# A change to a kernel

A Trainium2 kernel in raw Bass. Each change is traced through the code before it is run; then its result is given, and at the end why.

## The inputs

From the reference program:

~~~python
kernel_name = 'mk_seq_preln_d2_jaxref_r4_a28b4e'
~~~

The reference program's inputs, by name, type and shape:

~~~text
L0_attn_x: float32 [8, 512, 256]
L0_attn_Wqkv: float32 [768, 256]
L0_attn_bqkv: float32 [768]
L0_attn_Wproj: float32 [256, 256]
L0_attn_bproj: float32 [256]
L0_ffn_gate_w: float32 [256, 8]
L0_ffn_w1: float32 [8, 256, 1024]
L0_ffn_b1: float32 [8, 1024]
L0_ffn_w2: float32 [8, 1024, 256]
L0_ffn_b2: float32 [8, 256]
L1_attn_W_Q: float32 [16, 256, 1]
L1_attn_W_K: float32 [16, 256, 1]
L1_attn_W_V: float32 [16, 256, 64]
L1_attn_W_O: float32 [256, 64, 16]
L1_attn_ln1_w: float32 [256]
L1_attn_ln1_b: float32 [256]
L1_attn_ln2_w: float32 [256]
L1_attn_ln2_b: float32 [256]
L1_attn_W1: float32 [256, 1024]
L1_attn_b1: float32 [1024]
L1_attn_W2: float32 [1024, 256]
L1_attn_b2: float32 [256]
L1_ffn_router_w: float32 [256, 64]
L1_ffn_router_b: float32 [64]
L1_ffn_w1: float32 [64, 256, 64]
L1_ffn_b1: float32 [64, 64]
L1_ffn_w2: float32 [64, 64, 256]
L1_ffn_b2: float32 [64, 256]
L1_ffn_sw1: float32 [2, 256, 512]
L1_ffn_sb1: float32 [2, 512]
L1_ffn_sw2: float32 [2, 512, 256]
L1_ffn_sb2: float32 [2, 256]
~~~

## The kernel

This version passes the check below. Parts that the changes do not touch are left out, as marked.

~~~python
from contextlib import ExitStack
import numpy as np
import concourse.bass as bass
from concourse import mybir
F32 = mybir.dt.float32
F32R = mybir.dt.float32r
BF16 = mybir.dt.bfloat16
I32 = mybir.dt.int32
U32 = mybir.dt.uint32
ALU = mybir.AluOpType
ACT = mybir.ActivationFunctionType
AX = mybir.AxisListType
P = 128
B, S, D = 8, 512, 256
TOKENS = B * S
NT = TOKENS // P
# ... lines 17 to 25 left out
        self.sem = ctx.enter_context(nc.semaphore(name))
        self.name, self.per_turn, self.base, self.n = name, per_turn, base, 0
    def tick(self, amount=1):
        self.n += amount
        return amount
    def at(self, count, turn=None):
        return (0 if turn is None else turn * self.per_turn) + (self.base + count)
# ... lines 33 to 50 left out
def attention0_phase(nc, g, t):
    W3 = 3 * D
    with ExitStack() as ctx:
        def sb(name, shape, dt=F32):
            return ctx.enter_context(nc.sbuf_tensor("a0_" + name, shape, dt))
        def ps(name, shape=(P, 512), dt=F32):
            return ctx.enter_context(nc.psum_tensor("a0_" + name, list(shape), dt))
# ... lines 58 to 77 left out
        QUAD = 32
# ... lines 79 to 96 left out
        ring = [ps(f"ring{k}", (P, 2 * S)) for k in range(3)]
        pT = ps("pT")
        pO = ps("pO")
# ... lines 100 to 182 left out
        def _(sp):
# ... lines 184 to 188 left out
            for dst, src in (
                (w_raw, t["wqkv"].rearrange("(c p) n -> p c n", p=P)),
                (g.ident[:, :], t["ident"][:, :]),
                (wp_raw, t["wproj"].rearrange("(c p) n -> p c n", p=P)),
            ):
                sp.dma_start(dst, src).then_inc(loaded.sem, loaded.tick(16))
            for dst, src in (
# ... lines 196 to 199 left out
            ):
                sp.dma_start(dst, src).then_inc(rest_loaded.sem, rest_loaded.tick(16))
            load_x(1)
            for j in range(2):
                rows = slice(j * HALF, (j + 1) * HALF)
                for u in range(2):
                    cut = slice(u * HALF, (u + 1) * HALF)
                    sp.dma_start(const_raw[rows, 0, u, :], t["ident"][cut, :]).then_inc(const_loaded.sem, const_loaded.tick(16))
# ... lines 208 to 218 left out
            for rows, start in (("sorted_x", TOKENS), ("sorted_y", 0)):
                for at in range(start, BLOCKS * SLOT_TOKENS, TOKENS):
                    size = min(TOKENS, BLOCKS * SLOT_TOKENS - at)
                    dst, src = (t[name][a:a + size, :].rearrange("(p r) d -> p (r d)", p=P)
                                for name, a in ((rows, at), ("sorted_x", 0)))
                    sp.dma_start(dst, src).then_inc(spread_zeros.sem, spread_zeros.tick(16))
# ... lines 225 to 260 left out
        def _(dve):
# ... lines 262 to 294 left out
            def constants():
                dve.tensor_tensor(wp_lo[:, :, :], wp_raw, wp_hi[:, :, :], ALU.subtract).then_inc(w_split.sem, w_split.tick())
                assert w_split.n == SPLITS
                dve.tensor_copy(ident_r[:, :], g.ident[:, :]).then_inc(const_split.sem, const_split.tick())
# ... lines 299 to 350 left out
            def body(s, m, before, more):
# ... lines 352 to 355 left out
                for what, r in ORDER:
                    k = PLACE.get((what, r), 0) % 3
                    if not before and what == "a2":
# ... lines 359 to 362 left out
                        elif r == B - 2:
# ... lines 364 to 444 left out
        def _(pe):
# ... lines 446 to 450 left out
            def transpose_tokens(s, k):
                pe.wait_ge(xn_ready.sem, xn_ready.at(TB, s))
                for c in range(KC):
                    for n in range(TB):
                        last = pe.transpose(ring[k][:, c * S + n * P:c * S + (n + 1) * P], xn[:, n, c * P:(c + 1) * P],
                                            g.ident[:, :])
# ... lines 457 to 465 left out
            def transpose_att(s, k):
                pe.wait_ge(heads_taken.sem, heads_taken.at(PAIRS // 2, s))
                for c in range(KC):
                    for n in range(TB):
                        src = att[:, n, :, :].rearrange("p h d -> p (h d)")[:, c * P:(c + 1) * P]
                        last = pe.transpose(ring[k][:, c * S + n * P:c * S + (n + 1) * P], src, g.ident[:, :])
# ... lines 472 to 510 left out
            def body(s, m, before, more):
                pe.wait_ge(stacked.sem, stacked.at(2 * TB, s))
                absent = (() if before else ("t", "y")) + (() if more else ("x", "p"))
                for what, r in ORDER:
                    if what in absent:
                        continue
                    if (what, r) in PLACE:
# ... lines 518 to 524 left out
                        elif before:
                            wait_taken(*RINGED[held], s - 1)
                    if (what, r) in TURNED:
# ... lines 528 to 530 left out
                        elif before:
# ... lines 532 to 534 left out
                    elif what == "p":
                        project(s + 1, r, k)
                    elif what == "t":
                        transpose_att(s - 1, k)
                    elif what == "y":
                        project_att(s - 1, k)
                    elif what == "qk":
# ... lines 542 to 546 left out
                    elif what == "m":
# ... lines 548 to 552 left out
                    elif what in ("a0", "a1", "a2"):
# ... lines 554 to 566 left out
                    elif what in ("b0", "b1", "b2"):
# ... lines 568 to 580 left out
                    elif what in ("v0", "v1", "v2", "v3"):
                        group, sblk = r // 2, int(what[1])
                        if sblk == 0:
# ... lines 584 to 586 left out
                            elif before:
# ... lines 588 to 596 left out
                    elif what == "o":
                        pe.wait_ge(heads_out.sem, heads_out.at(r // 2 + 1, s))
                        for n in range(TB):
                            last = pe.transpose(pT[:, n * P:(n + 1) * P], heads_T[:, n * P:(n + 1) * P], g.ident[:, :])
# ... lines 601 to 608 left out
SLOT_TOKENS = 256
# ... lines 610 to 615 left out
def route0_phase(nc, g, t):
    with ExitStack() as ctx:
        def sb(name, shape, dt=F32):
            return ctx.enter_context(nc.sbuf_tensor("r0_" + name, shape, dt))
        def sig(name):
            return Signal(ctx, nc, "r0_" + name)
        GROUPS, GT = B // 2, 2 * TB
# ... lines 623 to 636 left out
        both = sb("both", [P, GT, E0], BF16)
# ... lines 638 to 658 left out
        def _(sp):
            for dst, src in (
# ... lines 661 to 664 left out
            ):
                sp.dma_start(dst, src).then_inc(loaded.sem, loaded.tick(16))
        @block.gpsimd
        def _(pool):
# ... lines 669 to 672 left out
            def scatter(q):
                for k in range(2):
                    pool.wait_ge(rows_ready.sem, rows_ready.at(2 * q + k + 1))
                    for n in tiles_of(q):
                        pool.indirect_dma_start(
                            out=t["sorted_x"][:, :], out_offset=bass.IndirectOffsetOnAxis(ap=g.row[k][:, n:n + 1], axis=0),
# ... lines 679 to 689 left out
        def _(dve):
# ... lines 691 to 718 left out
            def choose(q):
# ... lines 720 to 751 left out
                dve.tensor_tensor(both[:, :, :], pick[0][:, :, :], pick[1][:, :, :], ALU.add).then_inc(picked.sem, picked.tick())
            def place(q):
# ... lines 754 to 759 left out
                for k in range(2):
# ... lines 761 to 765 left out
                    dve.tensor_copy(g.row[k][:, cut], row_f[:, :]).then_inc(rows_ready.sem, rows_ready.tick())
# ... lines 767 to 856 left out
        def _(pe):
            def turn(q):
                for j in range(2):
# ... lines 860 to 862 left out
                    for c in range(KC):
                        for n in range(TB):
                            last = pe.transpose(yT_ps[j][:, c * S + n * P:c * S + (n + 1) * P],
                                                g.y[:, q * GT + j * TB + n, c * P:(c + 1) * P], g.ident[:, :])
# ... lines 867 to 877 left out
            def by_tokens(q):
                if q:
                    pe.wait_ge(logits_taken.sem, logits_taken.at(q))
                for j in range(2):
                    pe.wait_ge(experts_out.sem, experts_out.at(2 * q + j + 1))
                    for n in range(TB):
                        last = pe.matmul(lg_ps[:, (j * TB + n) * E0:(j * TB + n + 1) * E0], lgT[j][:, n * P:(n + 1) * P],
                                         g.ident[0:E0, 0:E0], start=True, stop=True)
                last.then_inc(logits_done.sem, logits_done.tick())
            def find_ranks(q):
# ... lines 888 to 890 left out
                pe.matmul(rank_ps[:, 0:GT * E0], tri[:, :], both[:, :, :].rearrange("p n e -> p (n e)"), start=True, stop=False)
                for n in range(GT - 1):
                    pe.matmul(rank_ps[:, (n + 1) * E0:GT * E0].rearrange("p (n e) -> p n e", e=E0), ones[:, :],
                              both[:, n:n + 1, :].broadcast_to([P, GT - 1 - n, E0]), start=False, stop=(n == GT - 2))
                for n in range(GT):
                    last = pe.matmul(count_ps, ones[:, :], both[:, n, :], start=(n == 0), stop=(n == GT - 1))
# ... lines 897 to 907 left out
def experts0_phase(nc, g, t):
    with ExitStack() as ctx:
        def sb(name, shape, dt=F32):
            return ctx.enter_context(nc.sbuf_tensor("e0_" + name, shape, dt))
# ... lines 912 to 923 left out
        h_ps = ctx.enter_context(nc.psum_tensor("e0_h_ps", [P, FC0 * SLOT_TOKENS], F32))
# ... lines 925 to 956 left out
        def transpose_x(pe, kn):
            for c in range(KC):
                for n in range(ST):
                    at = c * SLOT_TOKENS + n * P
                    last = pe.transpose(x_ps[:, at:at + P], xs[kn][:, n, c * P:(c + 1) * P], g.ident[:, :])
# ... lines 962 to 964 left out
        def _(sp):
            load(sp, 0, 0, lambda what: None)
            with sp.Fori(0, TURNS) as i:
                for k in range(2):
                    def free(what):
                        if what == "x":
                            sp.wait_ge(x_transposed.sem, x_transposed.at(k, i))
                        elif what == "w1":
                            sp.wait_ge(w1_split.sem, w1_split.at(3 * k, i))
                        elif what == "w2":
# ... lines 975 to 1051 left out
        def _(act):
# ... lines 1053 to 1056 left out
            def slot(k, i, more):
# ... lines 1058 to 1062 left out
                for b in range(BANKS):
                    act.wait_ge(h_done.sem, h_done.at(k * BANKS + b + 1, i))
                    act.wait_ge(h_lo.sem, h_lo.at((k - 1) * BANKS + b + 1, i))
                    for f in range(PER_BANK * b, PER_BANK * (b + 1)):
                        at = f * SLOT_TOKENS
                        act.activation(h[:, f, :], h_ps[:, at:at + SLOT_TOKENS], ACT.Gelu,
                                       bias=b1[k][:, f:f + 1]).then_inc(h_ready.sem, h_ready.tick())
# ... lines 1070 to 1088 left out
        def _(pe):
            pe.wait_ge(x_loaded.sem, x_loaded.at(0))
            transpose_x(pe, 0)
            def slot(k, i, more):
                pe.wait_ge(x_lo.sem, x_lo.at(k, i))
                for b in range(BANKS):
# ... lines 1095 to 1098 left out
                    for f in range(PER_BANK * b, PER_BANK * (b + 1)):
# ... lines 1100 to 1102 left out
                        for m, (l, r) in enumerate(ops):
                            last = pe.matmul(h_ps[:, at:at + SLOT_TOKENS], l, r, start=(m == 0), stop=(m == len(ops) - 1))
# ... lines 1105 to 1128 left out
HC = HD1 // P
# ... lines 1130 to 1132 left out
def attention1_phase(nc, g, t):
    with ExitStack() as ctx:
        def sb(name, shape, dt=F32):
            return ctx.enter_context(nc.sbuf_tensor("a1_" + name, shape, dt))
        def ps(name):
            return ctx.enter_context(nc.psum_tensor("a1_" + name, [P, S], F32))
        def sig(name, per_turn=0, base=0):
            return Signal(ctx, nc, "a1_" + name, per_turn, base)
        QUAD = 32
        ROWS = QUAD + H1
        parts = lambda name, shape: [sb(f"{name}_{part}", shape, F32R) for part in ("hi", "lo")]
        wqk, wv, wo = parts("wqk", [P, KC, 2, ROWS]), parts("wv", [P, KC, HD1]), parts("wo", [P, HC, D])
        w1, w2 = parts("w1", [P, KC, F1]), parts("w2", [P, FC1, D])
        scale1, shift1, scale2, shift2 = (sb(n_, [P, KC]) for n_ in ("scale1", "shift1", "scale2", "shift2"))
        b1 = sb("b1", [P, FC1])
        phase = sb("phase", [P, 1])
        both = sb("both", [P, ROWS])
        ones, floor = sb("ones", [P, 1]), sb("floor", [P, 1])
        KEYS, QUERIES = 2, 3
        keys = [sb(f"keys{k}", [P, 2, S]) for k in range(KEYS)]
        rows_store = nc.dram_tensor("rows_store", [2, 4, H1, S], F32, kind="Internal").ap()
        nothing, two_rows = sb("nothing", [P, P], F32R), sb("two_rows", [P, P], F32R)
        b2_raw, b2_rows = sb("b2_raw", [1, D]), sb("b2_rows", [P, 2, D], F32R)
        stats, mv = sb("stats", [P, 2 * TB, 6]), sb("mv", [P, NT, 2])
        var, inverse, newton, half, three_halves = (sb(n_, [P, 2, NT]) for n_ in ("var", "inverse", "newton", "half", "three_halves"))
        rstd, twice = inverse[:, 0, :], inverse[:, 1, :]
        minus, centre, centre2 = sb("minus", [P, NT]), sb("centre", [P, NT]), sb("centre2", [P, TB])
        stats2, mv2 = sb("stats2", [P, TB, 6]), sb("mv2", [P, TB, 2])
        var2, rstd2, newton2, half2 = (sb(n_, [P, TB]) for n_ in ("var2", "rstd2", "newton2", "half2"))
        mixed = sb("mixed", [P, TB, D])
        zn = sb("zn", [P, TB, D])
        yT = sb("yT", [P, KC, S])
        front_T = [parts(f"frontT{m}", [P, KC, S]) for m in range(2)]
        trig = sb("trig", [ROWS, 2, S])
        run, den = sb("run", [P, S]), sb("den", [ROWS, S])
        values_heads, running_hidden = sb("values_heads", [P, 4, S]), sb("running_hidden", [P, 4, S])
        heads = [values_heads[:, 2 + m, :] for m in range(2)]
        zf = values_heads[:, 0:2, :].rearrange("p a (b d) -> p (a b) d", d=D)
        hidden = [running_hidden[:, 2 + m, :] for m in range(2)]
        queries = [sb(f"queries{k}", [P, 2, S]) for k in range(QUERIES - 1)] + [running_hidden[:, 0:2, :]]
        weighted = sb("weighted", [P, 2, 2, S])
        with ExitStack() as early:
            arrived = [early.enter_context(nc.sbuf_tensor("a1_arrived_" + n_, [P, 4 * S], F32)) for n_ in ("wo", "w1", "w2")]
# ... lines 1176 to 1182 stand in the diff
        loaded, piece_hi, split = sig("loaded"), sig("piece_hi"), sig("split")
        staged = [sig(f"staged{k}") for k in range(3)]
        SET_UP = 13
        stat_step, seeded, refined = sig("stat_step", 2 * TB + 3, SET_UP), sig("seeded", 3), sig("refined", 12)
        centred = sig("centred", 2)
        znF, trF, yF_full, yF_hi, yF_lo = sig("znF", TB), sig("trF", KC), sig("yF_full", KC), sig("yF_hi", KC), sig("yF_lo", KC)
        angles, tanhs, trig_ready = sig("angles", 2), sig("tanhs", 2), sig("trig_ready", 1)
        front_step, den_done, den_taken, rows_ready = sig("front_step", 3), sig("den_done", 1), sig(
                "den_taken", 1), sig("rows_ready", 1)
        rows_stored = sig("rows_stored", 64)
        keys_landed = [sig(f"keys_landed{k}") for k in range(KEYS)]
        queries_landed = [sig(f"queries_landed{k}") for k in range(QUERIES)]
        v_done = sig("v_done", HC)
        weighted_ready, scanned, turned = sig("weighted_ready", 2 * HC), sig("scanned", 2 * HC), sig("turned", 2 * HC)
        heads_ready, heads_hi, heads_lo, wo_done = (sig(n_, HC) for n_ in ("heads_ready", "heads_hi", "heads_lo", "wo_done"))
        mixed_ready, back_step, seeded2, refined2 = sig("mixed_ready", TB), sig("back_step", 2 * TB + 3), sig("seeded2",
                3), sig("refined2", 12)
        x_plus = sig("x_plus", TB)
        znB, trB, yB_full, yB_hi, yB_lo = sig("znB", TB), sig("trB", KC), sig("yB_full", KC), sig("yB_hi", KC), sig("yB_lo", KC)
        up_done, hid_ready, hid_hi, hid_lo, down_done = (sig(n_, FC1) for n_ in ("up_done", "hid_ready", "hid_hi", "hid_lo",
                "down_done"))
        added = sig("added", TB, 1)
        block = ctx.enter_context(nc.Block())
        RING = TB
        got = lambda n, k: (zn, mixed)[k][:, n, :]
# ... lines 1208 to 1212 left out
        BIG = ((wqk, "wqk", KC, 2 * ROWS), (wv, "wv", KC, HD1), (wo, "wo", HC, D),
               (w1, "w1_1", KC, F1), (w2, "w2_1", FC1, D))
        part_of = lambda m, k: BIG[m][0][k][:, :, :, :].rearrange("p c q r -> p c (q r)") if BIG[m][0] is wqk else BIG[m][0][k][:, :, :]
        CHUNKS, BACK = B * HC, HC + 4
        STAGES = CHUNKS + BACK + 3
        live = lambda s: 0 <= s < B
        @block.sync
        def _(sp):
            for dst, src in (
                (scale1[:, :], t["ln1_w"][:, :]), (shift1[:, :], t["ln1_b"][:, :]),
                (scale2[:, :], t["ln2_w"][:, :]), (shift2[:, :], t["ln2_b"][:, :]),
                (b1[:, :], t["b1_1"][:, :]), (b2_raw[:, :], t["b2_1"].unsqueeze(0)),
                (both[:, :], t["both"][:, :]), (phase[:, :], t["phase"][:, :]),
            ):
                sp.dma_start(dst, src).then_inc(loaded.sem, loaded.tick(16))
            for m, (_, name, c, n) in enumerate(BIG):
                sp.dma_start(raw(m, c, n), t[name].rearrange("(c p) n -> p c n", p=P)).then_inc(staged[STAGED[m][0]].sem, 16)
            def store_rows(s, m):
                sp.wait_ge(rows_ready.sem, rows_ready.at(1, s))
                for j in range(2):
                    rows = slice(j * QUAD, j * QUAD + H1)
                    sp.dma_start(rows_store[m, j], trig[rows, 1, :]).then_inc(rows_stored.sem, rows_stored.tick(16))
                    sp.dma_start(rows_store[m, 2 + j], den[rows, :]).then_inc(rows_stored.sem, rows_stored.tick(16))
                sp.wait_ge(rows_stored.sem, rows_stored.at(64, s))
            def spread_keys(n):
                m, c, k = n // HC % 2, n % HC, n % KEYS
                for e in range(2):
                    row = rows_store[m, 0:2, 2 * c + e, :].unsqueeze(0).broadcast_to([DH1, 2, S])
                    sp.dma_start(keys[k][e * DH1:(e + 1) * DH1, :, :], row).then_inc(keys_landed[k].sem, 16)
            def spread_queries(n):
                m, c, k = n // HC % 2, n % HC, n % QUERIES
                for e in range(2):
                    row = rows_store[m, 2:4, 2 * c + e, :].unsqueeze(0).broadcast_to([DH1, 2, S])
                    sp.dma_start(queries[k][e * DH1:(e + 1) * DH1, :, :], row).then_inc(queries_landed[k].sem, 16)
# ... lines 1247 to 1255 left out
            for n in range(STAGES):
                s, c = n // HC, n % HC
                if c == 6 and live(s + 1):
                    store_rows(s + 1, (s + 1) % 2)
                if n + KEYS < CHUNKS:
                    sp.wait_ge(weighted_ready.sem, weighted_ready.at(2 * (n + 1)))
                    spread_keys(n + KEYS)
                for at in (() if c == 5 else (n - 1, n) if c == 6 else (n,)):
                    if at + QUERIES < CHUNKS:
                        sp.wait_ge(turned.sem, turned.at(2 * (at + 1)))
                        spread_queries(at + QUERIES)
                if c == 6 and live(s - 2):
# ... lines 1268 to 1270 left out
        def _(pool):
            def gather(s, tiles):
                for n in tiles:
                    if s >= 4:
                        pool.wait_ge(trB.sem, trB.at(KC, s - 4))
                        pool.wait_ge(x_plus.sem, x_plus.at(TB, s - 4))
                    elif s:
                        pool.wait_ge(combined.sem, combined.at(4 * (n // 2 + 1), s - 1))
                    for k in range(2):
                        row = s * TB + n
                        pool.indirect_dma_start(
                            out=got(n, k), out_offset=None, in_=t["sorted_y"][:, :],
                            in_offset=bass.IndirectOffsetOnAxis(ap=g.row[k][:, row:row + 1],
# ... lines 1284 to 1306 left out
            for n in range(STAGES):
                s, c, done, u = n // HC, n % HC, n - 1, n - BACK
                if 0 <= done < CHUNKS:
# ... lines 1310 to 1317 left out
                if 0 <= u < CHUNKS:
# ... lines 1319 to 1321 left out
                if c == 1 and live(s - 1):
                    refine(s - 1)
                if c == 1 and s >= 1 and live(s + 2):
                    refine_front(s + 2)
                if c == 2 and live(s - 1):
                    residual(s - 1)
                if c == 4 and live(s + 3):
                    gather(s + 3, range(2))
                if c == 5 and live(s + 3):
                    gather(s + 3, range(2, TB))
        @block.vector
        def _(dve):
            dve.memset(three_halves[:, :, :], 1.5).then_inc(stat_step.sem)
            dve.memset(ones[:, :], 1.0).then_inc(stat_step.sem)
            dve.memset(floor[:, :], COS_EPS).then_inc(stat_step.sem)
            dve.memset(newton[:, :, :], 0.0).then_inc(added.sem, added.base)
            dve.memset(run[:, :], 0.0).then_inc(stat_step.sem)
# ... lines 1339 to 1390 left out
            def front(s, m, at):
                if at in ("low0", "low1"):
                    c = int(at[3])
                    dve.wait_ge(yF_hi.sem, yF_hi.at(c + 1, s))
                    dve.tensor_tensor(front_T[m][1][:, c, :], yT[:, c, :], front_T[m][0][:, c, :],
                                      ALU.subtract).then_inc(yF_lo.sem, yF_lo.tick())
                if at == "keys":
                    dve.wait_ge(trig_ready.sem, trig_ready.at(1, s))
                    dve.tensor_tensor_scan(run[0:ROWS, :], ones[0:ROWS, :].broadcast_to([ROWS, S]), trig[:, 1, :], 0.0,
                                           ALU.mult, ALU.add).then_inc(front_step.sem)
                    dve.wait_ge(front_step.sem, front_step.at(1, s))
                    dve.tensor_tensor(run[0:ROWS, :], trig[:, 0, :], run[0:ROWS, :], ALU.mult).then_inc(front_step.sem)
                if at == "queries":
                    dve.wait_ge(den_taken.sem, den_taken.at(1, s))
                    dve.reciprocal(den[:, :], den[:, :]).then_inc(front_step.sem)
                    dve.wait_ge(front_step.sem, front_step.at(3, s))
                    dve.tensor_tensor(den[:, :], trig[:, 0, :], den[:, :], ALU.mult).then_inc(rows_ready.sem, rows_ready.tick())
            def back(s, at):
# ... lines 1409 to 1417 left out
                        dve.bn_stats(stats2[:, n, :], mixed[:, n, :]).then_inc(back_step.sem, back_step.tick())
                    dve.wait_ge(back_step.sem, back_step.at(TB, s))
                    dve.tensor_copy(half2[:, 0:1], stats2[:, 0, 0:1]).then_inc(back_step.sem, back_step.tick())
                    for n in range(TB):
                        dve.bn_aggr(mv2[:, n, :], stats2[:, n, :]).then_inc(back_step.sem, back_step.tick())
                    dve.wait_ge(back_step.sem, back_step.at(2 * TB + 1, s))
                    dve.tensor_scalar(var2[:, :], mv2[:, :, 1], EPS, None, ALU.add).then_inc(back_step.sem, back_step.tick())
                    dve.wait_ge(back_step.sem, back_step.at(2 * TB + 2, s))
                    dve.tensor_scalar(half2[:, :], var2[:, :], 0.5, None, ALU.mult).then_inc(seeded2.sem, seeded2.tick())
                    rsqrt_seed(dve, seeded2, s, rstd2[:, :], var2[:, :])
                if at == "norm":
                    dve.wait_ge(refined2.sem, refined2.at(12, s))
                    dve.scalar_tensor_tensor(out=centre2[:, :], in0=mv2[:, :, 0], scalar=-1.0, in1=rstd2[:, :], op0=ALU.mult,
                                             op1=ALU.mult).then_inc(back_step.sem, back_step.tick())
                if at == "low":
                    for c in range(KC):
                        dve.wait_ge(yB_hi.sem, yB_hi.at(c + 1, s))
                        dve.tensor_tensor(back_T[1][:, c, :], yT[:, c, :], back_T[0][:, c, :],
                                          ALU.subtract).then_inc(yB_lo.sem, yB_lo.tick())
                if at == "add":
                    dve.wait_ge(down_done.sem, down_done.at(FC1, s))
                    dve.wait_ge(x_plus.sem, x_plus.at(TB, s))
                    for n in range(TB):
                        dve.scalar_tensor_tensor(out=g.x[:, s * TB + n, :], in0=tile_of(out_ps, n),
# ... lines 1442 to 1457 stand in the diff
                if n >= 2:
                    dve.wait_ge(heads_ready.sem, heads_ready.at(n - 1))
                dve.tensor_tensor(weighted[:, k, j, :], row[:, :], queries[n % QUERIES][:, j, :],
                                  ALU.mult).then_inc(turned.sem, turned.tick())
            LEFT, RIGHT = range(0, 2), range(2, TB)
            combine(0, LEFT)
            combine(0, RIGHT)
            spread_of(0)
            low_weights(0)
            combine(1, LEFT)
            centre_of(0)
            combine(1, RIGHT)
            spread_of(1)
            front(0, 0, "low0")
            front(0, 0, "low1")
            low_weights(1)
            centre_of(1)
            combine(2, LEFT)
            front(0, 0, "keys")
            combine(2, RIGHT)
            spread_of(2)
            front(0, 0, "queries")
            low_weights(2)
            centre_of(2)
            for n in range(STAGES):
                s, c, m = n // HC, n % HC, (n // HC + 1) % 2
                if n < CHUNKS:
# ... lines 1485 to 1489 left out
                if 0 < n <= CHUNKS:
                    weigh_queries(n - 1, 1)
                if c == 5 and live(s - 2):
                    back(s - 2, "add")
                if c == 6 and live(s + 1):
                    front(s + 1, m, "queries")
                if n < CHUNKS:
# ... lines 1497 to 1499 left out
                if c == 4 and live(s - 1):
                    back(s - 1, "low")
                if n < CHUNKS:
# ... lines 1503 to 1505 left out
                if c == 0 and s >= 1 and live(s + 2):
                    spread_of(s + 2)
                if c == 1 and live(s + 1):
                    front(s + 1, m, "low0")
                    front(s + 1, m, "low1")
                if c == 1 and live(s - 1):
# ... lines 1512 to 1514 left out
                if c == 2 and live(s - 1):
                    back(s - 1, "norm")
                if c == 4 and live(s + 1):
                    front(s + 1, m, "keys")
                if c == 3 and s >= 1 and live(s + 2):
                    centre_of(s + 2)
                if c == 6 and live(s + 3):
                    combine(s + 3, LEFT)
                if c == 7 and live(s + 3):
                    combine(s + 3, RIGHT)
        @block.scalar
        def _(act):
            def high_weights(m):
                _, _, c, n = BIG[m]
                act.wait_ge(staged[STAGED[m][0]].sem, STAGED[m][1])
                act.activation(part_of(m, 0), raw(m, c, n), ACT.Copy).then_inc(piece_hi.sem, piece_hi.tick())
            token = lambda ap, s, n: ap[:, bass.ds(s * TB + n, 1)]
            def norm_front(s):
                act.wait_ge(centred.sem, centred.at(1, s))
                if s:
                    act.wait_ge(trF.sem, trF.at(KC, s - 1))
                for n in range(TB):
                    act.activation(zf[:, n, :], g.x[:, s * TB + n, :], ACT.Identity, bias=token(centre, s, n),
                                   scale=token(twice, s, n)).then_inc(znF.sem, znF.tick())
            def norm_back(s):
                act.wait_ge(back_step.sem, back_step.at(2 * TB + 3, s))
                for n in range(TB):
                    act.activation(zn[:, n, :], mixed[:, n, :], ACT.Identity, bias=centre2[:, n:n + 1],
                                   scale=rstd2[:, n:n + 1]).then_inc(znB.sem, znB.tick())
            def channels(s, c, ps_, done, full, high, dst, scale, shift):
                act.wait_ge(done.sem, done.at(c + 1, s))
                act.activation(yT[:, c, :], ps_[:, :], ACT.Identity, bias=shift[:, c:c + 1],
                               scale=scale[:, c:c + 1]).then_inc(full.sem, full.tick())
                act.wait_ge(full.sem, full.at(c + 1, s))
# ... lines 1549 to 1568 stand in the diff
                    act.wait_ge(hid_lo.sem, hid_lo.at(u - 1))
                act.activation(hidden[u % 2][:, :], h_ps[:, :], ACT.Gelu_apprx_tanh,
                               bias=b1[:, u % FC1:u % FC1 + 1]).then_inc(hid_ready.sem, hid_ready.tick())
                act.wait_ge(hid_ready.sem, hid_ready.at(u + 1))
                if u >= 2:
                    act.wait_ge(down_done.sem, down_done.at(u - 1))
                act.activation(hidden_parts[:, u % 2, 0, :], hidden[u % 2][:, :], ACT.Copy).then_inc(hid_hi.sem, hid_hi.tick())
            high_weights(0)
            norm_front(0)
            act.wait_ge(loaded.sem, loaded.at(8 * 16))
# ... lines 1579 to 1585 stand in the diff
            front(1, 1, "turn0")
            for n in range(STAGES):
                s, c, done, u = n // HC, n % HC, n - 1, n - BACK
                if 0 <= done < CHUNKS:
                    act.wait_ge(heads_ready.sem, heads_ready.at(done + 1))
                    if done == 0:
                        act.wait_ge(split.sem, split.at(3))
                    if done >= 2:
# ... lines 1594 to 1609 stand in the diff
                if c == 6 and live(s + 2):
                    norm_front(s + 2)
                if c == 7 and live(s + 2):
                    front(s + 2, s % 2, "turn0")
                if n in (1, 3):
                    high_weights(3 if n == 1 else 4)
        @block.tensor
        def _(pe):
            pe.wait_ge(loaded.sem, loaded.at(8 * 16))
            TERMS = ((0, 0), (0, 1), (1, 0))
            def product(out, pairs):
                ops = [(l[a], r[b]) for l, r in pairs for a, b in TERMS]
                for m, (l, r) in enumerate(ops):
                    last = pe.matmul(out, l, r, start=(m == 0), stop=(m == len(ops) - 1))
                return last
            def tiles_product(banks, left, right, c, chunks, opening):
                for bank in banks if c == 0 else ():
                    pe.matmul(bank[:, :], opening[:, :], b2_rows[:, :, :].rearrange("p k d -> p (k d)"), start=True, stop=False)
                for n in range(TB):
                    for m, (a, b) in enumerate(TERMS):
                        last = pe.matmul(tile_of(banks, n), left[:, c % 2, a, n * P:(n + 1) * P], right[b][:, c, :],
                                         start=False, stop=(c == chunks - 1 and m == 2 and n % 2 == 1))
# ... lines 1632 to 1638 stand in the diff
                if n == 0:
                    pe.wait_ge(split.sem, split.at(2))
                if n >= 2:
                    pe.wait_ge(turned.sem, turned.at(2 * (n - 1)))
                product(v_ps[n % 2][:, :], [([w[:, k, c * P:(c + 1) * P] for w in wv],
                                             [y[:, k, :] for y in front_T[s % 2]]) for k in range(KC)]).then_inc(v_done.sem,
                        v_done.tick())
            def turn_front(s, c):
                pe.wait_ge(znF.sem, znF.at(TB, s))
                turn_tokens(zf, c).then_inc(trF.sem, trF.tick())
            def turn_back(s, c):
                pe.wait_ge(znB.sem, znB.at(TB, s))
                if c:
                    pe.wait_ge(yB_full.sem, yB_full.at(c, s))
                turn_tokens(zn, c).then_inc(trB.sem, trB.tick())
            def find_angles(s, q):
                pe.wait_ge(yF_lo.sem, yF_lo.at(KC, s))
                if s == 0:
# ... lines 1657 to 1668 stand in the diff
                    pe.wait_ge(split.sem, split.at(4))
                if u % FC1 == 0:
                    pe.wait_ge(yB_lo.sem, yB_lo.at(KC, u // FC1))
                else:
                    pe.wait_ge(hid_ready.sem, hid_ready.at(u))
                c = u % FC1
                product(h_ps[:, :], [([w[:, k, c * P:(c + 1) * P] for w in w1],
                                      [y[:, k, :] for y in back_T]) for k in range(KC)]).then_inc(up_done.sem, up_done.tick())
            def down(u):
                if u == 0:
                    pe.wait_ge(split.sem, split.at(5))
                if u % FC1 == 0:
                    pe.wait_ge(added.sem, added.at(0, u // FC1))
                pe.wait_ge(hid_lo.sem, hid_lo.at(u + 1))
                tiles_product(out_ps, hidden_parts, w2, u % FC1, FC1, two_rows).then_inc(down_done.sem, down_done.tick())
            def weigh(n):
                if n == 0:
                    pe.wait_ge(split.sem, split.at(3))
                if n % HC == 0 and n:
                    pe.wait_ge(mixed_ready.sem, mixed_ready.at(TB, n // HC - 1))
                pe.wait_ge(heads_lo.sem, heads_lo.at(n + 1))
                tiles_product(wo_ps, head_parts, wo, n % HC, HC, nothing).then_inc(wo_done.sem, wo_done.tick())
            turn_front(0, 0)
            pe.wait_ge(yF_full.sem, yF_full.at(1, 0))
            turn_front(0, 1)
            find_angles(0, 0)
            find_angles(0, 1)
            pe.wait_ge(tanhs.sem, tanhs.at(2, 0))
            denominator(0)
            value(0)
            pe.wait_ge(den_taken.sem, den_taken.at(1, 0))
            turn_front(1, 0)
            for n in range(STAGES):
# ... lines 1702 to 1758 stand in the diff
CH = ROUTED + SHARED
FAR = -3.0e38
def experts1_phase(nc, g, t, out):
    with ExitStack() as ctx:
        def sb(name, shape, dt=F32):
            return ctx.enter_context(nc.sbuf_tensor("e1_" + name, shape, dt))
        def ps(name):
            return ctx.enter_context(nc.psum_tensor("e1_" + name, [P, 512], F32))
        def sig(name, per_turn=0, base=0):
            return Signal(ctx, nc, "e1_" + name, per_turn, base)
        parts = lambda name, shape: [sb(f"{name}_{part}", shape, F32R) for part in ("hi", "lo")]
        mv = sb("mv", [P, TB, 2])
        w1, w2 = parts("w1", [P, KC, CH * P]), parts("w2", [P, CH, D])
        BIASES = E1 + 2
        b2 = sb("b2", [P, D])
        SPREADS = 3
        spread = [sb(f"spread{k}", [P, S]) for k in range(SPREADS)]
        x_next = sb("x_next", [P, TB, D])
        stage_buf = sb("stage_buf", [P, 1024])
        x_res = sb("x_res", [P, TB, D])
        yT_next = sb("yT_next", [P, KC, S])
        picks = sb("picks", [P, 2, TB, E1])
        logits, expd = picks[:, 0], picks[:, 1]
        kept_one = sb("kept_one", [P, TB, BIASES])
        kept = kept_one[:, :, 0:E1]
        share_rows = picks[0:BIASES, :].rearrange("p a n e -> p (a n e)")
        share_store = nc.dram_tensor("share_store", [E1, S], F32, kind="Internal").ap()
# ... lines 1786 to 1794 left out
        h_ps = [ps("h0_ps"), ps("h1_ps")]
        pro_ps = ps("pro_ps")
        y_ps = [ps(f"y{n}_ps") for n in range(TB)]
# ... lines 1798 to 1812 left out
        PIECES = []
# ... lines 1814 to 1823 left out
        def stage(k, src):
            return STAGES[k] if len(src.shape) == 2 else STAGES[k].rearrange("p (c d) -> p c d", d=D)
        @block.sync
        def _(sp):
# ... lines 1828 to 1833 left out
            def load_piece(m):
                src = PIECES[m][2]
                if m >= len(STAGES):
                    sp.wait_ge(w_ready.sem, w_ready.at(m - len(STAGES) + 1))
                sp.dma_start(stage(m % 2, src), src).then_inc(staged[m % 2].sem, staged[m % 2].tick(16))
# ... lines 1839 to 1842 left out
            def spread_shares(r):
                k = r % SPREADS
                for e in range(2):
                    row = share_store[2 * r + e:2 * r + e + 1, :]
                    sp.dma_start(spread[k][e * F1E:(e + 1) * F1E, :],
                                 row.broadcast_to([F1E, S])).then_inc(spread_landed[k].sem, 16)
# ... lines 1849 to 1851 left out
            for dst, src in (
# ... lines 1853 to 1855 left out
            ):
                sp.dma_start(dst, src).then_inc(small.sem, small.tick(16))
# ... lines 1858 to 2021 left out
        def _(act):
# ... lines 2023 to 2037 left out
            def silu(i, q):
# ... lines 2039 to 2042 left out
                act.activation(h[:, q % 2, :], h_ps[q % 2][:, :], ACT.Silu, bias=b1[:, c:c + 1]).then_inc(h_ready.sem,
                        h_ready.tick())
            def high(i, q):
# ... lines 2046 to 2052 left out
                elif at >= 2:
# ... lines 2054 to 2075 left out
        def _(pe):
            TERMS = ((0, 0), (0, 1), (1, 0))
            def turn(i, k):
# ... lines 2079 to 2081 left out
                for n in range(TB):
                    last = pe.transpose(pro_ps[:, n * P:(n + 1) * P], x_next[:, n, k * P:(k + 1) * P], g.ident[:, :])
# ... lines 2084 to 2093 left out
            def turn_shares(i):
                pe.wait_ge(share_ready.sem, share_ready.at(i + 1))
                for n in range(TB):
                    last = pe.matmul(pro_ps[0:BIASES, n * P:(n + 1) * P], kept_one[:, n, :], g.ident[:, :],
                                     start=True, stop=True)
                last.then_inc(shares_done.sem, shares_done.tick())
            def up(i, q):
# ... lines 2101 to 2107 left out
                for cols in (slice(0, S // 2), slice(S // 2, S)):
                    ops = [(w1[a][:, k, c * P:(c + 1) * P], yT[b][:, k, cols]) for k in range(KC) for a, b in TERMS]
                    for m, (l, r) in enumerate(ops):
                        last = pe.matmul(h_ps[q % 2][:, cols], l, r, start=(m == 0), stop=(m == len(ops) - 1))
# ... lines 2112 to 2152 left out
def build(nc, t, out):
    with ExitStack() as ctx:
        g = Globals()
        g.ident = ctx.enter_context(nc.sbuf_tensor("ident_f32", [P, P], F32))
# ... lines 2157 to 2161 left out
        with ExitStack() as room:
# ... lines 2163 to 2165 left out
            g.row = [room.enter_context(nc.sbuf_tensor(f"row{k}", [P, NT], I32)) for k in range(2)]
# ... lines 2167 to 2175 left out
def layouts(a):
# ... lines 2177 to 2183 left out
    angles = (pos[:, None] / np.float32(10000.0) ** (np.arange(0, DH0, 2,
                                                               dtype=np.float32) / np.float32(DH0))).astype(np.float32)
    rope = np.stack([np.cos(angles), np.sin(angles)], axis=-1).reshape(S, DH0).astype(np.float32)
# ... lines 2187 to 2191 left out
    out["ident"] = np.eye(P, dtype=np.float32)
# ... lines 2193 to 2203 left out
    out["wqk"] = rows.reshape(2 * 48, D).T
    out["phase"] = np.repeat(np.array([[np.pi / 2], [0.0], [0.0], [0.0]], np.float32), 32, axis=0)
    out["both"] = np.tile(np.eye(32, 48, dtype=np.float32) + np.eye(32, 48, 32, dtype=np.float32), (4, 1))
# ... lines 2207 to 2239 left out
~~~

## The check

Each version is built for the chip and then run in the instruction-level simulator with its race detector on. The run must end, and the outputs must be finite and agree with the reference within bounds. A version can fail by a data race, a semaphore race, a deadlock, NaN or inf, wrong values, a read of memory that it has not written, or a refusal by the build. The simulator fills memory that was never written with NaN and refuses most reads of bytes that still belong to an earlier tile. The race detector takes semaphore waits and drains, with what follows from them, as order. Queue order serves between TensorE's matmuls and transposes, except in the row-tile case below; on another engine it does not order a compute instruction's write after an earlier compute instruction's read, whatever the distance. It also counts as data races, when nothing orders them, two engines on one PSUM bank and 32-partition quadrant, reads included; two matmuls from different row tiles of one tiling mode into one bank and quadrant; and two Pool instructions in which different Q7 cores both read or both write the same 16 partitions, the cores being counted from each operand's start partition. A wait on an engine's compute instruction covers its earlier compute instructions. Most reads of SBUF or PSUM bytes last written under another tensor's name are refused, padding included.

## Change 1, to the kernel above

~~~diff
--- before.py
+++ after.py
@@ -1176,7 +1176,8 @@
         head_parts = sb("head_parts", [P, 2, 2, S], F32R)
         back_T = parts("backT", [P, KC, S])
         hidden_parts = sb("hidden_parts", [P, 2, 2, S], F32R)
-        v_ps, run_ps, h_ps = [ps("v0_ps"), ps("v1_ps")], ps("run_ps"), ps("h_ps")
+        sums = sb("sums", [P, S])
+        v_ps, turn_ps, h_ps = [ps("v0_ps"), ps("v1_ps")], ps("turn_ps"), ps("h_ps")
         wo_ps = [ps("wo0_ps"), ps("wo1_ps")]
         out_ps = [ps("out0_ps"), ps("out1_ps")]
         tile_of = lambda banks, n: banks[n // 2][:, (n % 2) * D:(n % 2 + 1) * D]
@@ -1442,16 +1443,16 @@
                                                  scalar=token(minus, s, n), in1=g.x[:, s * TB + n, :],
                                                  op0=ALU.add, op1=ALU.add).then_inc(added.sem, added.tick())
             def weigh_keys(n, j):
-                k, out = n % 2, run_ps if j == 0 else v_ps[n % 2]
+                k, out = n % 2, sums if j == 0 else v_ps[n % 2]
                 dve.tensor_tensor(out[:, :], v_ps[k][:, :], keys[k][:, j, :],
                                   ALU.mult).then_inc(weighted_ready.sem, weighted_ready.tick())
             def sum_up(n, j):
-                row = run_ps if j == 0 else v_ps[n % 2]
+                row = sums if j == 0 else v_ps[n % 2]
                 dve.wait_ge(weighted_ready.sem, weighted_ready.at(2 * n + j + 1))
                 dve.tensor_tensor_scan(row[:, :], ones[:, :].broadcast_to([P, S]), row[:, :], 0.0, ALU.mult,
                                        ALU.add).then_inc(scanned.sem, scanned.tick())
             def weigh_queries(n, j):
-                k, row = n % 2, run_ps if j == 0 else v_ps[n % 2]
+                k, row = n % 2, sums if j == 0 else v_ps[n % 2]
                 if j == 0:
                     dve.wait_ge(queries_landed[n % QUERIES].sem, queries_landed[n % QUERIES].at(32 * (n // QUERIES + 1)))
                 dve.wait_ge(scanned.sem, scanned.at(2 * n + j + 1))
@@ -1549,20 +1550,21 @@
                 act.activation(dst[0][:, c, :], yT[:, c, :], ACT.Copy).then_inc(high.sem, high.tick())
             def front(s, m, at):
                 if at in ("turn0", "turn1"):
-                    channels(s, int(at[4]), h_ps, trF, yF_full, yF_hi, front_T[m], scale1, shift1)
-                if at == "angles":
-                    for q in range(2):
-                        act.wait_ge(angles.sem, angles.at(q + 1, s))
-                        act.activation(trig[:, q, :], h_ps[0:ROWS, :], ACT.Tanh).then_inc(tanhs.sem, tanhs.tick())
+                    channels(s, int(at[4]), turn_ps, trF, yF_full, yF_hi, front_T[m], scale1, shift1)
+                if at in ("angle0", "angle1"):
+                    q = int(at[5])
+                    act.wait_ge(angles.sem, angles.at(q + 1, s))
+                    act.activation(trig[:, q, :], turn_ps[0:ROWS, :], ACT.Tanh).then_inc(tanhs.sem, tanhs.tick())
+                if at == "trig":
                     act.wait_ge(tanhs.sem, tanhs.at(2, s))
                     act.activation(trig[:, :, :], trig[:, :, :], ACT.Sin, scale=float(np.pi / 4),
                                    bias=phase[0:ROWS, :]).then_inc(trig_ready.sem, trig_ready.tick())
                 if at == "denominator":
                     act.wait_ge(den_done.sem, den_done.at(1, s))
-                    act.activation(den[:, :], h_ps[0:ROWS, :], ACT.Identity, bias=floor[0:ROWS, :]).then_inc(den_taken.sem,
+                    act.activation(den[:, :], turn_ps[0:ROWS, :], ACT.Identity, bias=floor[0:ROWS, :]).then_inc(den_taken.sem,
                             den_taken.tick())
             def back_channel(s, c):
-                channels(s, c, h_ps, trB, yB_full, yB_hi, back_T, scale2, shift2)
+                channels(s, c, turn_ps, trB, yB_full, yB_hi, back_T, scale2, shift2)
             def hidden_chunk(u):
                 act.wait_ge(up_done.sem, up_done.at(u + 1))
                 if u >= 2:
@@ -1579,7 +1581,9 @@
             front(0, 0, "turn0")
             front(0, 0, "turn1")
             high_weights(1)
-            front(0, 0, "angles")
+            front(0, 0, "angle0")
+            front(0, 0, "angle1")
+            front(0, 0, "trig")
             norm_front(1)
             front(0, 0, "denominator")
             high_weights(2)
@@ -1594,16 +1598,20 @@
                         act.wait_ge(wo_done.sem, wo_done.at(done - 1))
                     act.activation(head_parts[:, done % 2, 0, :], heads[done % 2][:, :], ACT.Copy).then_inc(heads_hi.sem,
                             heads_hi.tick())
+                if c == 2 and live(s + 1):
+                    front(s + 1, (s + 1) % 2, "angle0")
+                if c == 3 and live(s - 1):
+                    back_channel(s - 1, 0)
                 if 0 <= u < CHUNKS:
                     hidden_chunk(u)
                 if c == 0 and live(s + 1):
                     front(s + 1, (s + 1) % 2, "turn1")
                 if c == 2 and live(s + 1):
-                    front(s + 1, (s + 1) % 2, "angles")
+                    front(s + 1, (s + 1) % 2, "angle1")
+                    front(s + 1, (s + 1) % 2, "trig")
                 if c == 2 and live(s - 1):
                     norm_back(s - 1)
                 if c == 3 and live(s - 1):
-                    back_channel(s - 1, 0)
                     back_channel(s - 1, 1)
                 if c == 5 and live(s + 1):
                     front(s + 1, (s + 1) % 2, "denominator")
@@ -1632,7 +1640,7 @@
                 return last
             def turn_tokens(src, c):
                 for n in range(TB):
-                    last = pe.transpose(h_ps[:, n * P:(n + 1) * P], src[:, n, c * P:(c + 1) * P], g.ident[:, :])
+                    last = pe.transpose(turn_ps[:, n * P:(n + 1) * P], src[:, n, c * P:(c + 1) * P], g.ident[:, :])
                 return last
             def value(n):
                 s, c = n // HC, n % HC
@@ -1657,12 +1665,12 @@
                     pe.wait_ge(split.sem, split.at(1))
                 if q:
                     pe.wait_ge(tanhs.sem, tanhs.at(2 * s + 1))
-                product(h_ps[0:ROWS, :], [([w[:, k, q, :] for w in wqk],
+                product(turn_ps[0:ROWS, :], [([w[:, k, q, :] for w in wqk],
                                            [y[:, k, :] for y in front_T[s % 2]]) for k in range(KC)]).then_inc(angles.sem,
                         angles.tick())
             def denominator(s):
                 pe.wait_ge(front_step.sem, front_step.at(2, s))
-                pe.matmul(h_ps[0:ROWS, :], both[:, :], run[:, :], start=True, stop=True).then_inc(den_done.sem,
+                pe.matmul(turn_ps[0:ROWS, :], both[:, :], run[:, :], start=True, stop=True).then_inc(den_done.sem,
                         den_done.tick())
             def up(u):
                 if u == 0:
@@ -1702,57 +1710,45 @@
                 s, c, u = n // HC, n % HC, n - BACK
                 if n + 1 < CHUNKS:
                     value(n + 1)
-                if c == 0 and live(s + 1):
-                    pe.wait_ge(yF_full.sem, yF_full.at(1, s + 1))
-                if c in (1, 2) and live(s + 1):
-                    pe.wait_ge(yF_full.sem, yF_full.at(2, s + 1))
-                if c in (3, 4, 5) and live(s + 1):
-                    pe.wait_ge(tanhs.sem, tanhs.at(2, s + 1))
-                if c == 6 and live(s + 1):
-                    pe.wait_ge(den_taken.sem, den_taken.at(1, s + 1))
                 def bring_down():
                     if 0 <= u - 1 < CHUNKS:
                         down(u - 1)
                 def weigh_heads():
                     if 0 <= n - 2 < CHUNKS:
                         weigh(n - 2)
-                def hidden_read():
-                    if 0 <= u < CHUNKS:
-                        pe.wait_ge(hid_ready.sem, hid_ready.at(u + 1))
-                if c == 1:
+                if c in (1, 4):
+                    if c == 4:
+                        bring_down()
                     weigh_heads()
-                if c == 4:
-                    bring_down()
-                    weigh_heads()
+                if c == 2 and live(s + 1):
+                    find_angles(s + 1, 0)
+                if c == 3 and live(s - 1):
+                    if live(s + 1):
+                        pe.wait_ge(tanhs.sem, tanhs.at(2, s + 1))
+                    elif live(s):
+                        pe.wait_ge(den_taken.sem, den_taken.at(1, s))
+                    turn_back(s - 1, 0)
                 if 0 <= u < CHUNKS:
                     up(u)
-                if c not in (4, 5):
-                    bring_down()
                 if c == 5:
                     weigh_heads()
                 if c == 0 and live(s + 1):
-                    hidden_read()
+                    pe.wait_ge(yF_full.sem, yF_full.at(1, s + 1))
                     turn_front(s + 1, 1)
-                if c == 2 and live(s + 1):
-                    hidden_read()
-                    find_angles(s + 1, 0)
-                if c == 3 and live(s - 1):
-                    hidden_read()
-                    turn_back(s - 1, 0)
-                if c == 5 and live(s + 1):
-                    hidden_read()
-                    denominator(s + 1)
-                if c == 7 and live(s + 2):
-                    hidden_read()
-                    turn_front(s + 2, 0)
-                if c == 5:
-                    bring_down()
-                if c not in (1, 4, 5):
-                    weigh_heads()
                 if c == 2 and live(s + 1):
                     find_angles(s + 1, 1)
                 if c == 3 and live(s - 1):
                     turn_back(s - 1, 1)
+                if c == 5 and live(s + 1):
+                    pe.wait_ge(tanhs.sem, tanhs.at(2, s + 1))
+                    denominator(s + 1)
+                if c == 7 and live(s + 2):
+                    pe.wait_ge(den_taken.sem, den_taken.at(1, s + 1))
+                    turn_front(s + 2, 0)
+                if c != 4:
+                    bring_down()
+                if c not in (1, 4, 5):
+                    weigh_heads()
 E1, TOPK1, F1E = 64, 8, 64
 ROUTED = E1 * F1E // P
 SHARED = 2 * 512 // P
~~~

### Trace

**Step 1, hunks.**
- Hunk 1: adds SBUF `sums` [P, S]; bank `run_ps` becomes `turn_ps`.
- Hunk 2: `weigh_keys`, `sum_up` and `weigh_queries` at j = 0 use `sums` instead of the PSUM bank.
- Hunk 3: ACT reads channels, angles and denominator from `turn_ps`; "angles" splits into "angle0", "angle1" and "trig".
- Hunk 4: prologue calls follow the split.
- Hunk 5: in the ACT loop, "angle0" (c == 2) and `back_channel(s - 1, 0)` (c == 3) move ahead of `hidden_chunk(u)`.
- Hunks 6 and 7: PE transposes, angles and denominator write `turn_ps`.
- Hunk 8: in the PE loop, general waits and `hidden_read` go; `find_angles(s+1, 0)` and `turn_back(s-1, 0)` move ahead of `up(u)`; `down` moves later in most stages.

**Step 2, sizes.** `keys` rows of DH1 for e in 0..1 fill 128 partitions, so DH1 = 64. `ROWS` = 32 + H1, and layouts use 48, so H1 = 16. Hence HD1 = 1024 and HC = 8. `down_done` and `up_done` share u over CHUNKS = 64, so FC1 = 8. BACK = 12 and STAGES = 79. At n = 8s + c, u = 8s + c - 12.

**Step 3, space.** PSUM holds v0, v1, turn, h, wo0, wo1, out0 and out1: eight banks, as before. SBUF per partition in bytes:
- weight parts 67072; keys and two queries 16384; nothing, two_rows and b2 buffers 4096;
- mixed, zn, yT 12288; front_T 16384; trig, run, den 8192;
- values_heads, running_hidden, weighted 24576; head_parts, back_T, hidden_parts 24576, the same size as the three early `arrived` buffers;
- small tensors about 2460; g.x 32768 and ident 512.

That is about 209308, and `sums` makes 211356 against about 212800 (about 208 KiB). The remaining Globals tensors are left out beyond `g.row` (256). About 1.2 KB is left on the printed lines, so no refusal follows from them.

**Step 4, `sums` operands.** `weigh_keys(n, 0)` reads `v_ps` (PSUM) and `keys` (SBUF), and writes `sums`: one PSUM input, legal. The scan reads `ones` and `sums`, both starting at partition 0. `weigh_queries` reads `sums` and `queries`, also both at partition 0, so no quadrant mismatch arises. Each read follows a wait: `weighted_ready.at(2n+j+1)`, then `scanned.at(2n+j+1)`. The first access is the write at n = 0, so nothing unwritten is read. Reuse at n + 1 needs `turned` from `weigh_queries(n, 0)`; the DVE loop lines that would hold such a wait are left out, and the diff does not alter them.

**Step 5, does PE overwrite `turn_ps` before ACT has read it?**
- c == 0: `yF_full.at(1, s+1)` precedes `turn_front(s+1, 1)`. Covered.
- c == 2: `find_angles(s+1, 0)` waits `yF_lo.at(KC, s+1)`, which follows yF_hi and yF_full of both channels. The q = 1 call waits `tanhs.at(2s+3)`. Covered.
- c == 3: `tanhs.at(2, s+1)` before `turn_back(s-1, 0)`; the c = 1 call waits `yB_full.at(1, s-1)`.
- c == 5: does the denominator wait for the ACT read of back channel 1? It waits only tanhs and front_step, but at c == 4 u = 8(s-1), so `up` waited `yB_lo.at(KC, s-1)`. That covers it.
- c == 7: `den_taken.at(1, s+1)`. Covered.
- Tail: s = 7 uses `den_taken.at(1, 7)`; s = 8 comes after `up(48)` at n = 60 waited yB_lo of 6.

The bank is ordered throughout.

**Step 6, `h_ps` with `hidden_read` gone.** `up(u)` waits `hid_ready.at(u)` unless u % 8 == 0. For u = 8 (n = 20, c = 4), `bring_down()` comes first, and `down(7)` waits `hid_lo.at(8)`, which follows the ACT read by `hidden_chunk(7)`. The bank is safe there too.

**Step 7, ordering loops.** At c == 2, PE runs angles 0, up, angles 1; ACT runs angle0, hidden, angle1. At c == 3, PE runs turn_back 0, up, turn_back 1; ACT runs back_channel 0, hidden, back_channel 1. The sequences match. `turn_back` needs znB from ACT's c == 2 stage, already issued. No cycle appears.

**Step 8, does the moved `back_channel(s - 1, 0)` overwrite something `up(u)` still reads?** The full `channels` body is visible: `act.wait_ge(done.sem, done.at(c + 1, s))`, write yT, wait `full`, then `act.activation(dst[0][:, c, :], yT[:, c, :], ACT.Copy)`. Here dst is `back_T`, so it writes `back_T[0][:, 0, :]`. `up(u)` takes `[y[:, k, :] for y in back_T]` as its moving operands for every u. `back_T` has one copy, not one per s.

Take n = 19: s = 2, c = 3, u = 7. `up(7)` is the last chunk of group 0, and still needs group 0's `back_T`. The new PE order is `turn_back(1, 0)`, which ticks trB to at(1, 1), then `up(7)`. The new ACT order is `back_channel(1, 0)`, then `hidden_chunk(7)`.

The old ACT order ran `hidden_chunk(7)` first, and its `act.wait_ge(up_done.sem, up_done.at(u + 1))` held the write until `up(7)` finished. Now that wait comes afterwards.

**Step 9, can another wait cover it?** In stage 19 ACT first handles done = 18: `heads_ready.at(19)` and `wo_done.at(17)`. The latter is `weigh(16)`, issued at PE stage 18, before `up(7)`. `heads_ready` for chunk 18 depends on DVE work fed by `value(18)`, also issued before `up(7)`. The trB wait names `turn_back(1, 0)`, issued ahead of `up(7)`; a wait covers earlier instructions, not later ones. The self-wait on `yB_full` orders only ACT. In the other direction `up(7)` waits only `hid_ready.at(7)`, from stage 18.

So ACT's write to `back_T[0][:, 0, :]` and PE's read of it are unordered. It recurs at n = 27, 35, up to 67 (s = 8, u = 55). At n = 11, u = -1 and no `up` runs, so the first group is clean.

**Step 10, the yT side.** `back_channel` also writes `yT[:, 0, :]`. Its last DVE readers were the yF_lo subtractions at c == 1, which PE awaited before the angles, ahead of trB. That write is ordered.

**Step 11, forecast.** The new PSUM bank and the missing `hidden_read` waits close. The reordering at c == 3 leaves a write-after-read on `back_T` between ACT and PE with no semaphore chain, first at n = 19. It is missing on every schedule, so the race detector should report it. Wrong values would be possible only if ACT's copy really overtook the matmuls, and tight SBUF is a smaller risk. The expected failure is a data race.

Verdict before the run: it fails with a data race (chance of passing: 4 in 100).

### Result

The version failed with a data race.

~~~text
RaceCondition: Single-core race (core 0)
WRITE(a1_backT_hi) without proper synchronization with prior op READ(a1_backT_hi) which is PE instruction #9842, but this WRITE is only synchronized with PE instructions through #9839.
Prior Instruction I-12742 :  PE Matmult out=[dt.float32@a1_h_ps_set:[[512, 128], [1, 512]]] in=[dt.float32r@a1_backT_hi_set:[[1024, 128], [1, 512]], dt.float32r@a1_w1_lo_set+896:[[2048, 128], [1, 128]]] start_tensor_calc=False stop_tensor_calc=False tile_size=(128, 128) tile_position=(0, 0) 
Current Instruction I-11442 : ACT Activation wait:S[a1_yB_full]>=3 out=[dt.float32r@a1_backT_hi_set:[[1024, 128], [1, 512]]] in=[dt.float32@a1_yT_set:[[1024, 128], [1, 512]], 0, 1, 0] func=ActivationFunctionType.Copy  update:S[a1_yB_hi]++1
~~~

## Trying a fix

Step 8 found it: yB_full>=3 marks back_channel(1, 0) at n = 19. PE #9842, third matmul of up(7), reads a1_backT_hi; ACT is ordered only through #9839, turn_back(1, 0). ACT needs up_done.at(u + 1) before that channel, whose position can stay.

~~~diff
--- before.py
+++ after.py
@@ -1602,4 +1602,6 @@
                     front(s + 1, (s + 1) % 2, "angle0")
                 if c == 3 and live(s - 1):
+                    if u >= 0:
+                        act.wait_ge(up_done.sem, up_done.at(u + 1))
                     back_channel(s - 1, 0)
                 if 0 <= u < CHUNKS:
~~~

The wait puts ACT's copy after the last chunk that reads the old back_T; DVE's low part follows through yB_hi. At n = 11, u is -1 and the wait is skipped. A cycle is the new risk, but up(7) needs hid_ready.at(7) from the previous stage, and turn_back(1, 0) needs znB and tanhs, also issued earlier. A later fault around turn_ps or in left-out DVE lines could still show, though the printed waits close. Chance of passing: 90 in 100.

The patched version passed the check.

The run confirms that the added wait closes the race without a deadlock in the simulator; the patched version was not run on a chip. It cures the fault and keeps the moved calls, `sums` and `turn_ps`. It gives up the overlap of channel 0 with `up(u)`, its yT write included. Only the copy into `back_T` needs the wait, so it could stand before that copy in `channels` (not run).

## Why change 1 failed

The rule is the check's: between two engines order comes from semaphore waits and drains, with what follows from them, and a wait on an engine's compute instruction covers its earlier compute instructions, not later ones. Before the change, the `up_done` wait in `hidden_chunk(u)` came first on ACT. The Trainium skill's architecture page calls unsynchronised access by two engines a real hazard; a chip could multiply one group's last chunk by the next group's activations.

The trace in hindsight. The forecast was right. Step 8 decided it, and step 9 closed the other waits.

Step 10 is false in the tail. "Its last DVE readers were the yF_lo subtractions at c == 1" holds for s = 1 to 6. At s = 7 and 8 `live(s + 1)` is false, and the last DVE reader is `back(s - 2, "low")`, run at c == 4 of the stage group before. PE's `yB_lo` wait in `up` at that c == 4 orders it, so the conclusion stands. Step 1's "`down` moves later in most stages" is also off: it moves later at c = 0, 2, 3 and 7, four of the eight, and keeps its place at c = 1, 4, 5 and 6; nothing rested on it.

Step 4's reuse of `sums` and step 9's `heads_ready` chain rest on left-out lines. The first message shows that the build got through, which settles step 3's space doubt. The patched version keeps `sums`, `turn_ps` and PE's order at c == 3, and it passed. That supports steps 4 to 6, and step 7 at c == 2 and c == 3, there with the added wait in place.

To carry over. When a producer's write is moved ahead of another call on its engine, list the waits inside that call. For a buffer without a second copy, check that the semaphore still awaited is raised after the last reader of the old contents, at the final chunk of a group.
